# A change to a kernel

A Trainium2 kernel in raw Bass. Each change is traced through the code before it is run; then its result is given, and at the end why.

## The inputs

From the reference program:

~~~python
kernel_name = 'mk_seq_preln_d1_jaxref_r8_2ebc8a'
_drawn_inputs = setup_inputs
def setup_inputs(seed: int=0):
    np.random.seed(seed)
    _w = jnp.asarray
    def _L0_attn_setup():
        import jax, jax.numpy as jnp
        import numpy as np
        HIDDEN = 256
        N_HEADS = 16
        HEAD_DIM = HIDDEN // N_HEADS
        def rotate_half(x):
            x1, x2 = jnp.split(x, 2, axis=-1)
            return jnp.concatenate([-x2, x1], axis=-1)
        key = jax.random.key(seed)
        k0, k1, k2, k3, k4 = jax.random.split(key, 5)
        B, S = (1, 256)
        scale = 1.0 / np.sqrt(HIDDEN)
        return {'hidden_states': jax.random.normal(k0, (B, S, HIDDEN), dtype=jnp.float32), 'Wq': jax.random.normal(k1, (HIDDEN, HIDDEN), dtype=jnp.float32) * scale, 'Wk': jax.random.normal(k2, (HIDDEN, HIDDEN), dtype=jnp.float32) * scale, 'Wv': jax.random.normal(k3, (HIDDEN, HIDDEN), dtype=jnp.float32) * scale, 'Wo': jax.random.normal(k4, (HIDDEN, HIDDEN), dtype=jnp.float32) * scale, 'gate': jnp.zeros((1, N_HEADS, 1, 1), dtype=jnp.float32)}
    _L0_attn_in = _L0_attn_setup()
    def _L0_ffn_setup():
        import jax, jax.numpy as jnp
        import numpy as np
        B, S, D, H = (4, 256, 256, 1024)
        def fwht(x):
            orig_shape = x.shape
            n = orig_shape[-1]
            x = x.reshape(-1, n)
            h = 1
            while h < n:
                xb = x.reshape(-1, n // (2 * h), 2, h)
                a = xb[:, :, 0, :]
                b = xb[:, :, 1, :]
                x = jnp.stack([a + b, a - b], axis=2).reshape(-1, n)
                h *= 2
            scale = jnp.asarray(1.0 / np.sqrt(n), dtype=x.dtype)
            return (x * scale).reshape(orig_shape)
        key = jax.random.key(seed)
        kx, k1, k2, k3 = jax.random.split(key, 4)
        x = jax.random.normal(kx, (B, S, D), dtype=jnp.float32)
        W1 = jax.random.normal(k1, (H, D), dtype=jnp.float32) * (1.0 / np.sqrt(D))
        W2 = jax.random.normal(k2, (D, H), dtype=jnp.float32) * (1.0 / np.sqrt(H))
        W3 = jax.random.normal(k3, (H, D), dtype=jnp.float32) * (1.0 / np.sqrt(D))
        return {'x': x, 'W1': W1, 'W2': W2, 'W3': W3}
    _L0_ffn_in = _L0_ffn_setup()
    _d = {'L0_attn_hidden_states': _L0_attn_in['hidden_states'], 'L0_attn_Wq': _L0_attn_in['Wq'], 'L0_attn_Wk': _L0_attn_in['Wk'], 'L0_attn_Wv': _L0_attn_in['Wv'], 'L0_attn_Wo': _L0_attn_in['Wo'], 'L0_attn_gate': _L0_attn_in['gate'], 'L0_ffn_W1': _L0_ffn_in['W1'], 'L0_ffn_W2': _L0_ffn_in['W2'], 'L0_ffn_W3': _L0_ffn_in['W3']}
    _x0 = _d['L0_attn_hidden_states']
    _d['L0_attn_hidden_states'] = jax.random.normal(jax.random.fold_in(jax.random.key(seed), 1), (4, 256, 256), dtype=_x0.dtype)
    del _x0
    return _d
def setup_inputs(seed=0):
    import zlib
    import numpy as np
    out = dict(_drawn_inputs(seed))
    spreads = {'L0_attn_gate': (0.0, 2.0)}
    factors = {}
    for name, (base, spread) in spreads.items():
        noise = np.random.default_rng([zlib.crc32(name.encode()), seed]).standard_normal(out[name].shape)
        drawn = base * np.exp(spread * noise) if base else spread * noise
        out[name] = jnp.asarray(drawn.astype(out[name].dtype))
    for name, factor in factors.items():
        out[name] = (out[name] * factor).astype(out[name].dtype)
    return out
~~~

## The kernel

This version passes the check below. Parts that the changes do not touch are left out, as marked.

~~~python
from contextlib import ExitStack
import numpy as np
import concourse.bass as bass
from concourse import mybir
F32 = mybir.dt.float32
F32R = mybir.dt.float32r
ALU = mybir.AluOpType
ACT = mybir.ActivationFunctionType
AX = mybir.AxisListType
P = 128
NB, S, D = 4, 256, 256
NH, HD = 16, 16
FF = 1024
TT = S // P
DC = D // P
FC = FF // P
NG = NH // 4
HH = NH // DC
STRIP = 32
VW = HD + 1
MAXROW = 64
EPS = 1e-5
SCALE = HD ** -0.5
C_ID, C_HAD, C_COS, C_SIN, C_MASK = 0, P, 2 * P, 2 * P + S, 2 * P + 2 * S
NCONST = C_MASK + HH
# ... lines 26 to 40 left out
def build(nc, x, wqT, wkT, wvT, woT, gate, w1T, w3T, w2T, const, out):
    with ExitStack() as ctx:
# ... lines 43 to 48 left out
        score_bank = [bank("score_bank0"), bank("score_bank1")]
        exp_bank = [bank("exp_bank0"), bank("exp_bank1")]
        pv_bank = bank("pv_bank")
        misc_bank = [bank("misc_bank0"), bank("misc_bank1")]
        down_bank = bank("down_bank")
        xs = sb("xs", [P, NB, TT, D])
        cst = sb("cst", [P, NCONST])
        ident = cst[:, C_ID:C_ID + P]
        had = cst[:, C_HAD:C_HAD + P]
        cos2 = cst[:, C_COS:C_COS + S].unsqueeze(1).broadcast_to([P, 2, S])
        sin2 = cst[:, C_SIN:C_SIN + S].unsqueeze(1).broadcast_to([P, 2, S])
        mask = cst[:, C_MASK:C_MASK + HH].unsqueeze(2).broadcast_to([P, HH, VW])
        wide_raw = sb("wide_raw", [P, 2, DC, FF])
# ... lines 62 to 67 stand in the diff
        wqkv_lo = sb("wqkv_lo", [P, 3, DC, D], F32R)
        w13_hi = sb("w13_hi", [P, 2, DC, FF], F32R)
        w13_lo = sb("w13_lo", [P, 2, DC, FF], F32R)
        w2_hi = sb("w2_hi", [P, FC, D], F32R)
        w2_lo = sb("w2_lo", [P, FC, D], F32R)
        wo = sb("wo", [P, NG, D])
# ... lines 74 to 79 left out
        hT_hi = sb("hT_hi", [P, DC, S], F32R)
        hT_lo = sb("hT_lo", [P, DC, S], F32R)
        h2T_hi = sb("h2T_hi", [P, DC, S], F32R)
        h2T_lo = sb("h2T_lo", [P, DC, S], F32R)
        prod = sb("prod", [P, 4, 2, S])
# ... lines 85 to 88 left out
        feat = sb("feat", [P, DC, 2, S])
        q_stack = sb("q_stack", [P, NH, S], F32R)
        k_stack = sb("k_stack", [P, NH, S], F32R)
        v_strips = [sb("v_strips0", [P, TT, NH, STRIP]), sb("v_strips1", [P, TT, NH, STRIP])]
        kfT = sb("kfT", [P, TT, D])
        mem = sb("mem", [P, DC, HH, STRIP])
        rowmax = sb("rowmax", [P, TT, NH])
# ... lines 96 to 103 stand in the diff
        inv = sb("inv", [P, 2, STRIP])
        ginv = sb("ginv", [P, 2, STRIP])
        ginv_rows = wide_raw[0:4, 1, :, :]
# ... lines 107 to 118 left out
        (ln_stats, ln_mv, ln_ve, ln_rstd, ln_xn, hT_ps, hT_hi_s, hT_lo_s, h2T_ps, h2T_hi_s, h2T_lo_s) = [
            sem(n) for n in ("ln_stats ln_mv ln_ve ln_rstd ln_xn hT_ps hT_hi_s hT_lo_s h2T_ps h2T_hi_s h2T_lo_s").split()]
# ... lines 121 to 125 left out
        (score_ps, rowmax_s, maxT_ps, nm_hi_s, nm_lo_s, maxrow_in, exp_ps, prob_s, pv_group, att_sb, den_in, den_lin_in,
         inv_s, ginv_s, ginv_row, rden_in, norm_att, norm_lin, comb_s, wo_ps, x2_s) = [sem(n) for n in (
             "score_ps rowmax_s maxT_ps nm_hi_s nm_lo_s maxrow_in exp_ps prob_s pv_group att_sb den_in den_lin_in "
             "inv_s ginv_s ginv_row rden_in norm_att norm_lin comb_s wo_ps x2_s").split()]
# ... lines 130 to 136 stand in the diff
        LN_ORDER.append((1, 0))
        for r in ROUNDS:
# ... lines 139 to 142 left out
        LN = {key: n for n, key in enumerate(LN_ORDER)}
# ... lines 144 to 147 left out
        def _(sp):
            def xv(ap, b):
                return ap[b].rearrange("(t p) d -> p t d", p=P)
# ... lines 151 to 165 left out
            def load_stacks(b, c):
# ... lines 167 to 171 left out
                for m, stack, slots in ((0, q_stack, (0, 1, 0)), (1, k_stack, (0, 0, 1))):
                    for s, half in enumerate(slots):
                        sp.dma_start(stack[HD * s:HD * s + HD, HH * c:HH * c + HH, :].bitcast(F32),
                                     parts[b, half, c, m].rearrange("(h d) n -> d h n", d=HD)).then_inc(stack_in[c], 16)
            def load_max(b):
                for k, (t, ready) in enumerate(((nmT_hi, nm_hi_s), (nmT_lo, nm_lo_s))):
                    sp.wait_ge(ready, b + 1)
                    for tt in range(TT):
                        sp.dma_start(q_stack[MAXROW + k:MAXROW + k + 1, :, tt * P:tt * P + P].bitcast(F32),
# ... lines 181 to 186 stand in the diff
                    if r < 0:
                        load_stacks(0, 0)
                        load_stacks(0, 1)
                if has(r):
                    sp.wait_ge(lin_sb, 2 * (r + 1))
                    if r >= 1:
# ... lines 193 to 198 stand in the diff
                if has(r):
                    sp.wait_ge(att_sb, 2 * (r + 1))
# ... lines 201 to 229 stand in the diff
                act.dma_start(wo[STRIP * j:STRIP * j + HD, :, :],
                              woT.rearrange("(g j e) n -> j e g n", j=4, e=HD)[j]).then_inc(wo_in, 16)
            act.wait_ge(wqkv_in, 48)
            act.activation(wqkv_hi[:], wqkv_raw, ACT.Copy).then_inc(wqkv_hi_s, 1)
# ... lines 234 to 243 left out
            def evac_v(b):
                act.wait_ge(v_ps, b + 1)
                if b < 2:
                    act.wait_ge(v_const, 4)
                else:
                    act.wait_ge(pv_group, NG * (b - 1))
                act.activation(v_strips[b % 2][:, :, :, 0:HD],
                               misc_bank[0][:].rearrange("p t (h e) -> p t h e", e=HD), ACT.Copy).then_inc(v_sb, 1)
            def exp_elu(b):
                act.wait_ge(neg_s, b + 1)
                act.activation(elu, elu, ACT.Exp).then_inc(elu_s, 1)
            def evac_kfT(b):
                act.wait_ge(kfT_ps, b + 1)
# ... lines 257 to 279 stand in the diff
            def evac_att(b, u):
                act.wait_ge(pv_group, NG * b + 2 * u + 2)
                if b >= 1:
                    act.wait_ge(wo_ps, b)
                act.activation(att[:, 2 * u:2 * u + 2, :], pv_bank[:], ACT.Copy).then_inc(att_sb, 1)
            def evac_h2T(b):
                act.wait_ge(h2T_ps, b + 1)
# ... lines 287 to 352 stand in the diff
            pool.memset(wo[:], 0.0).then_inc(wo_zero, 1)
            pool.memset(q_stack[:].bitcast(F32), 0.0).then_inc(stack_zero, 1)
            def ln_power(n):
                if n == 0:
                    pool.wait_ge(mhalf_set, 1)
                pool.wait_ge(ln_ve, n + 1)
                if n >= 1:
                    pool.wait_ge(ln_xn, TT * n)
                pool.tensor_tensor(rstd[:], var_eps[:], mhalf[:], ALU.pow).then_inc(ln_rstd, 1)
            def rope_sums(b):
# ... lines 363 to 365 left out
                    pool.wait_ge(part_lo_s, b)
                pool.wait_ge(rope_prod, 4 * b + 2)
# ... lines 368 to 375 stand in the diff
                pool.tensor_tensor(hid_lo[:, n % 3, :], ffn_work[n % 3], hid_hi[:, n % 3, :].bitcast(F32),
                                   ALU.subtract).then_inc(hid_lo_s, 1)
            def norm_linear(b):
# ... lines 379 to 381 left out
                pool.tensor_tensor(v, v, rden[:, 1, :], ALU.mult).then_inc(norm_lin, 1)
            ln_power(0)
            ln_power(1)
            pool.memset(k_stack[:].bitcast(F32), 0.0).then_inc(k_zero, 1)
            pool.wait_ge(k_zero, 1)
# ... lines 387 to 405 stand in the diff
                dve.memset(v_strips[k][:], 0.0).then_inc(v_const, 1)
            dve.memset(mem[:], 0.0).then_inc(mem_zero, 1)
# ... lines 408 to 410 left out
            def ln_statistics(n):
# ... lines 412 to 440 left out
            def low_h2T(b):
                dve.wait_ge(h2T_hi_s, b + 1)
                dve.tensor_tensor(h2T_lo[:], misc_bank[0][:], h2T_hi[:].bitcast(F32), ALU.subtract).then_inc(h2T_lo_s, 1)
            def row_maxima(b, heads):
                for h in heads:
                    n = NH * b + h
                    dve.wait_ge(score_ps, n + 1)
# ... lines 448 to 462 stand in the diff
                    dve.wait_ge(parts_out, 32 * b)
                dve.tensor_tensor(part_lo[:], roped[:], part_hi[:].bitcast(F32), ALU.subtract).then_inc(part_lo_s, 1)
# ... lines 465 to 485 left out
            def normalise(b):
                dve.wait_ge(rden_in, 32 * (b + 1))
                dve.wait_ge(den_in, 16 * (b + 1))
                v = att[:].rearrange("p g n -> p (g n)")
                dve.tensor_tensor(v, v, rden[:, 0, :], ALU.mult).then_inc(norm_att, 1)
                dve.wait_ge(norm_att, b + 1)
                dve.wait_ge(norm_lin, b + 1)
                dve.tensor_tensor(att[:], att[:], lin, ALU.add).then_inc(comb_s, 1)
            def first_residual(b):
                dve.wait_ge(wo_ps, b + 1)
                dve.tensor_tensor(xs[:, b], xs[:, b], misc_bank[1][:], ALU.add).then_inc(x2_s, 1)
            def low_max(b):
# ... lines 498 to 513 stand in the diff
                if b == 0:
                    dve.wait_ge(gate_s, 3)
                else:
                    dve.wait_ge(ginv_s, 2 * b)
                dve.reciprocal(inv[:], den[:]).then_inc(inv_s, 1)
                dve.wait_ge(inv_s, b + 1)
                if b >= 1:
                    dve.wait_ge(ginv_row, 32 * b)
                for k in range(2):
                    dve.tensor_scalar(ginv[:, k, :], inv[:, k, :], gate2[:, k:k + 1], None, ALU.mult).then_inc(ginv_s, 1)
            def second_residual(b):
# ... lines 525 to 544 stand in the diff
            dve.wait_ge(wqkv_hi_s, 1)
            ln_normalise(0)
            dve.tensor_tensor(wqkv_lo[:], wqkv_raw, wqkv_hi[:].bitcast(F32), ALU.subtract).then_inc(wqkv_lo_s, 1)
# ... lines 548 to 598 stand in the diff
            def claim(bank):
                if bank.name in free:
                    pe.wait_ge(*free[bank.name])
                return bank
            def three(out_ap, lhs, rhs, start, stop, **kw):
                pe.matmul(out_ap, lhs[0], rhs[0], start=start, stop=False, **kw)
                pe.matmul(out_ap, lhs[0], rhs[1], start=False, stop=False, **kw)
                return pe.matmul(out_ap, lhs[1], rhs[0], start=False, stop=stop, **kw)
            def transpose_rows(n):
                which, b = LN_ORDER[n]
                done, reader = ((hT_ps, hT_lo_s), (h2T_ps, h2T_lo_s))[which - 1]
                if n == 0:
                    pe.wait_ge(const_in, 16)
                pe.wait_ge(ln_xn, TT * (n + 1))
                bank = claim(misc_bank[0])
                for c in range(DC):
                    for tt in range(TT):
# ... lines 616 to 644 stand in the diff
                    if h % HH == 0:
                        pe.wait_ge(stack_in[h // HH], 96 * (b + 1))
                    bank = claim(score_bank[h % 2])
                    for tt in range(TT):
                        mm = pe.matmul(bank[:, tt, :], q_stack[0:MAXROW, h, tt * P:tt * P + P], k_stack[0:MAXROW, h, :],
                                       start=True, stop=True)
                    mm.then_inc(score_ps, 1)
# ... lines 652 to 658 stand in the diff
                if h == 0:
                    pe.wait_ge(maxrow_in, 64 * (b + 1))
                bank = claim(exp_bank[h % 2])
                for tt in range(TT):
                    mm = pe.matmul(bank[:, tt, :], k_stack[:, h, tt * P:tt * P + P], q_stack[:, h, :],
                                   start=True, stop=True)
                mm.then_inc(exp_ps, 1)
                free[bank.name] = (prob_s, NH * b + h + 1)
            def product_v(b, g):
# ... lines 668 to 670 left out
                bank = claim(pv_bank) if g % 2 == 0 else pv_bank
                for tt in range(TT):
                    for j in range(4):
                        h = 4 * g + j
                        mm = pe.matmul(bank[STRIP * j:STRIP * j + STRIP, g % 2, :], v_strips[b % 2][:, tt, h, :],
# ... lines 676 to 682 stand in the diff
                    for c in range(DC):
# ... lines 684 to 689 stand in the diff
                for c in range(DC):
                    for tt in range(TT):
                        mm = pe.matmul(bank[:, c, 0:HH * VW], kfT[:, tt, c * P:c * P + P],
                                       v_strips[b % 2][:, tt, HH * c:HH * c + HH, 0:VW],
# ... lines 694 to 736 stand in the diff
                pe.wait_ge(hid_hi_s, n + 1)
                pe.wait_ge(hid_lo_s, n + 1)
                bank = claim(down_bank) if c == 0 else down_bank
                for tt in range(TT):
                    rows = slice(tt * P, tt * P + P)
                    mm = three(bank[:, tt, :], (hid_hi[:, n % 3, rows], hid_lo[:, n % 3, rows]),
                               (w2_hi[:, c, :], w2_lo[:, c, :]), c == 0 and tt == 0, c == FC - 1,
# ... lines 744 to 804 stand in the diff
    from concourse.bass_utils import run_bass_kernel_spmd
    def turned(w):
        return np.ascontiguousarray(np.asarray(w).T)
    gates = np.ascontiguousarray(np.repeat(np.asarray(L0_attn_gate).reshape(NG, 4).T.reshape(NH, 1), P // NH, axis=0))
# ... lines 809 to 821 left out
~~~

## The check

Each version is built for the chip and then run in the instruction-level simulator with its race detector on. The run must end, and the outputs must be finite and agree with the reference within bounds. A version can fail by a data race, a semaphore race, a deadlock, NaN or inf, wrong values, a read of memory that it has not written, or a refusal by the build. The simulator fills memory that was never written with NaN and refuses most reads of bytes that still belong to an earlier tile.

## Change 1, to the kernel above

~~~diff
--- before.py
+++ after.py
@@ -62,6 +62,7 @@
         narrow_raw = sb("narrow_raw", [P, 2048])
         wqkv_raw = narrow_raw[:, 0:3 * DC * D].rearrange("p (m c n) -> p m c n", m=3, c=DC)
         w2_raw = narrow_raw[:, :].rearrange("p (c n) -> p c n", c=FC)
+        w2_b = wide_raw[:, 1, :, :].rearrange("p c (k n) -> p (c k) n", n=D)
         rden = narrow_raw[:, :].rearrange("p (k n) -> p k n", k=2)
         ffn_work = [wide_raw[:, 0, 0, 256 * k:256 * k + 256] for k in range(3)]
         wqkv_hi = sb("wqkv_hi", [P, 3, DC, D], F32R)
@@ -96,8 +97,6 @@
         nmT_hi = sb("nmT_hi", [TT * NH, P], F32R)
         nmT_lo = sb("nmT_lo", [TT * NH, P], F32R)
         prob = sb("prob", [P, 8, TT, S])
-        w2_a = prob[:, 0:4, :, :].rearrange("p a b n -> p (a b) n")
-        w2_b = prob[:, 4:8, :, :].rearrange("p a b n -> p (a b) n")
         att = sb("att", [P, NG, S])
         lin = wide_raw[:, 0, 1, :].rearrange("p (g n) -> p g n", g=NG)
         den = sb("den", [P, 2, STRIP])
@@ -130,7 +129,12 @@
         (up_ps, tanh_s, gated_s, hid_s, hid_hi_s, hid_lo_s, down_ps, y_s, y_out) = [sem(n) for n in (
             "up_ps tanh_s gated_s hid_s hid_hi_s hid_lo_s down_ps y_s y_out").split()]
         block = ctx.enter_context(nc.Block())
-        ROUNDS = range(-1, NB + 1)
+        ROUNDS = range(-1, NB + 2)
+        LAST = FC * NB
+        def chunk(b, c):
+            return FC * b + c if 0 <= b < NB else None
+        def chunk_bank(n):
+            return (exp_bank if n % FC >= 6 else score_bank)[n % 2]
         def has(b):
             return 0 <= b < NB
         LN_ORDER = []
@@ -181,6 +185,9 @@
                                      t[tt * NH:tt * NH + NH, :].bitcast(F32)).then_inc(maxrow_in, 16)
             def den_rows(src, k, signal):
                 sp.dma_start(den[:, k, :], src[HD:P:STRIP].rearrange("p g n -> p (g n)")).then_inc(signal, 16)
+            def store(b):
+                sp.wait_ge(y_s, b + 1)
+                sp.dma_start(xv(out, b), xs[:, b]).then_inc(y_out, 16)
             for r in ROUNDS:
                 if has(r + 1):
                     write_parts(r + 1)
@@ -193,6 +200,8 @@
                         sp.wait_ge(inv_s, r)
                     den_rows(lin, 1, den_lin_in)
                     load_max(r)
+                if has(r - 2):
+                    store(r - 2)
                 if has(r) and has(r + 1):
                     load_stacks(r + 1, 0)
                     load_stacks(r + 1, 1)
@@ -201,29 +210,26 @@
                     den_rows(att, 0, den_in)
                     sp.wait_ge(ginv_s, 2 * (r + 1))
                     if r == 0:
-                        sp.wait_ge(w13_lo_s, 1)
+                        sp.wait_ge(w2_lo_s, 1)
                     else:
                         sp.wait_ge(rden_in, 32 * r)
                     for k in range(2):
                         sp.dma_start(ginv_rows[:, k, :], ginv[:, k, :]).then_inc(ginv_row, 16)
                     sp.wait_ge(ginv_row, 32 * (r + 1))
                     if r == 0:
-                        sp.wait_ge(had_ps, 4)
+                        sp.wait_ge(fly, 6)
                     else:
                         sp.wait_ge(norm_lin, r)
                         sp.wait_ge(norm_att, r)
                     for k in range(2):
                         sp.dma_start(rden[:, k, :],
                                      ginv_rows[:, k, :].unsqueeze(1).broadcast_to([4, STRIP, NG * S])).then_inc(rden_in, 16)
-                if has(r - 1):
-                    sp.wait_ge(y_s, r)
-                    sp.dma_start(xv(out, r - 1), xs[:, r - 1]).then_inc(y_out, 16)
             sp.wait_ge(y_out, 16 * NB)
             sp.wait_ge(parts_out, 32 * NB)
         @block.scalar
         def _(act):
+            act.dma_start(cst[:], const).then_inc(const_in, 16)
             act.dma_start(wqkv_raw[:, 2], wvT.rearrange("(c p) n -> p c n", p=P)).then_inc(wqkv_in, 16)
-            act.dma_start(cst[:], const).then_inc(const_in, 16)
             act.dma_start(gcol[:], gate).then_inc(gate_in, 16)
             act.wait_ge(wo_zero, 1)
             for j in range(4):
@@ -257,23 +263,20 @@
                 if b >= 1:
                     act.wait_ge(mem_ps, b)
                 act.activation(kfT[:], misc_bank[0][:], ACT.Copy).then_inc(kfT_sb, 1)
-            def evac_lin(b):
-                for u in range(2):
-                    act.wait_ge(lin_ps, 2 * b + u + 1)
-                    if b == 0:
-                        act.wait_ge(w13_lo_s, 1)
-                    else:
-                        act.wait_ge(comb_s, b)
-                    act.activation(lin[:, 2 * u:2 * u + 2, :], misc_bank[u][:], ACT.Copy).then_inc(lin_sb, 1)
+            def evac_lin(b, u):
+                act.wait_ge(lin_ps, 2 * b + u + 1)
+                if b == 0:
+                    act.wait_ge(w13_lo_s, 1)
+                else:
+                    act.wait_ge(comb_s, b)
+                act.activation(lin[:, 2 * u:2 * u + 2, :], misc_bank[u][:], ACT.Copy).then_inc(lin_sb, 1)
             def split_max(b):
                 act.wait_ge(maxT_ps, b + 1)
                 if b >= 1:
                     act.wait_ge(maxrow_in, 64 * b)
-                act.activation(nmT_hi[:], misc_bank[1][0:TT * NH, 0, 0:P], ACT.Copy, scale=-1.0).then_inc(nm_hi_s, 1)
+                act.activation(nmT_hi[:], pv_bank[0:TT * NH, 0, 0:P], ACT.Copy, scale=-1.0).then_inc(nm_hi_s, 1)
             def exp_head(b, h):
                 act.wait_ge(exp_ps, NH * b + h + 1)
-                if b == 0 and h == 0:
-                    act.wait_ge(w2_lo_s, 1)
                 if NH * b + h >= 8:
                     act.wait_ge(pv_group, (NH * b + h - 8) // 4 + 1)
                 act.activation(prob[:, h % 8], exp_bank[h % 2][:], ACT.Exp, scale=SCALE).then_inc(prob_s, 1)
@@ -287,66 +290,80 @@
                 if b >= 1:
                     act.wait_ge(up_ps, FC * b)
                 act.activation(h2T_hi[:], misc_bank[0][:], ACT.Copy).then_inc(h2T_hi_s, 1)
-            def ffn_tanh(b, c):
-                n = FC * b + c
+            def ffn_tanh(n):
                 act.wait_ge(up_ps, n + 1)
                 if n == 0:
                     act.wait_ge(w13_lo_s, 1)
                 if n >= 3:
                     act.wait_ge(hid_hi_s, n - 2)
                     act.wait_ge(hid_lo_s, n - 2)
-                act.activation(ffn_work[n % 3], score_bank[c % 2][:, 0, :], ACT.Tanh, scale=0.5).then_inc(tanh_s, 1)
-            def split_hid(b, c):
-                n = FC * b + c
+                act.activation(ffn_work[n % 3], chunk_bank(n)[:, 0, :], ACT.Tanh, scale=0.5).then_inc(tanh_s, 1)
+            def split_hid(n):
                 act.wait_ge(hid_s, n + 1)
                 if n >= 3:
                     act.wait_ge(down_ps, n - 2)
                 act.activation(hid_hi[:, n % 3, :], ffn_work[n % 3], ACT.Copy).then_inc(hid_hi_s, 1)
+            def ffn_step(n):
+                if n is not None:
+                    if n < LAST:
+                        ffn_tanh(n)
+                    if 1 <= n <= LAST:
+                        split_hid(n - 1)
             def split_wide():
                 act.wait_ge(w13_in, 32)
                 act.activation(w13_hi[:], wide_raw[:], ACT.Copy).then_inc(w13_hi_s, 1)
-            def prepare_w2():
+            def gate_exponential():
                 act.wait_ge(gate_in, 16)
                 act.activation(gexp[:], gcol[:], ACT.Exp, scale=-1.0).then_inc(gate_exp, 1)
-                for u, src in enumerate((score_bank[0], score_bank[1], exp_bank[0], exp_bank[1])):
-                    act.wait_ge(had_ps, u + 1)
-                    act.activation(w2_a[:, 2 * u:2 * u + 2, :], src[:], ACT.Copy, scale=1.0 / 64).then_inc(had_sb, 1)
+            def evac_hadamard(u):
+                act.wait_ge(had_ps, u + 1)
+                act.activation(w2_raw[:, 2 * u:2 * u + 2, :], score_bank[u % 2][:], ACT.Copy, scale=1.0 / 64).then_inc(had_sb, 1)
+            def split_w2():
                 act.wait_ge(fly, 6)
                 act.activation(w2_hi[:], w2_b, ACT.Copy).then_inc(w2_hi_s, 1)
             evac_hT(0)
             for r in ROUNDS:
+                ffn_step(chunk(r - 2, 6))
                 if has(r + 1):
+                    evac_v(r + 1)
                     split_parts(r + 1)
-                    evac_v(r + 1)
                 if r < 0:
                     split_wide()
-                if has(r):
-                    evac_lin(r)
+                    gate_exponential()
+                if has(r):
+                    evac_lin(r, 0)
+                ffn_step(chunk(r - 2, 7))
+                if has(r):
                     split_max(r)
+                    evac_lin(r, 1)
                 if has(r - 1):
                     evac_h2T(r - 1)
-                    for c in range(4):
-                        ffn_tanh(r - 1, c)
-                        split_hid(r - 1, c)
+                ffn_step(chunk(r - 1, 0))
+                ffn_step(chunk(r - 1, 1))
                 for g in range(NG):
                     if has(r):
-                        for h in range(4 * g, 4 * g + 4):
-                            exp_head(r, h)
-                        if g == 2:
+                        exp_head(r, 4 * g)
+                        exp_head(r, 4 * g + 1)
+                    ffn_step(chunk(r - 1, 2 + g))
+                    if r == 0:
+                        evac_hadamard(g)
+                    if has(r):
+                        exp_head(r, 4 * g + 2)
+                        exp_head(r, 4 * g + 3)
+                    if g == 0 and has(r + 1):
+                        exp_elu(r + 1)
+                    if g == 2:
+                        if has(r):
                             evac_att(r, 0)
-                    if has(r - 1):
-                        ffn_tanh(r - 1, 4 + g)
-                        split_hid(r - 1, 4 + g)
-                    if g == 1 and has(r + 1):
-                        exp_elu(r + 1)
+                        if has(r + 1):
+                            evac_kfT(r + 1)
                 if has(r):
                     evac_att(r, 1)
-                if has(r + 1):
-                    evac_kfT(r + 1)
                 if has(r + 2):
                     evac_hT(r + 2)
-                if r < 0:
-                    prepare_w2()
+                if r == 0:
+                    split_w2()
+            ffn_step(LAST)
         @block.gpsimd
         def _(pool):
             pool.memset(mhalf[:], -0.5).then_inc(mhalf_set, 1)
@@ -368,8 +385,9 @@
                 pool.tensor_tensor(roped[:, 0], prod[:, 0], prod[:, 1], ALU.subtract).then_inc(rope_sum, 1)
                 pool.wait_ge(rope_prod, 4 * b + 4)
                 pool.tensor_tensor(roped[:, 1], prod[:, 2], prod[:, 3], ALU.add).then_inc(rope_sum, 1)
-            def hid_low(b, c):
-                n = FC * b + c
+            def hid_low(n):
+                if n is None or n < 0:
+                    return
                 pool.wait_ge(hid_hi_s, n + 1)
                 if n >= 3:
                     pool.wait_ge(down_ps, n - 2)
@@ -387,19 +405,25 @@
             pool.memset(k_stack[MAXROW:MAXROW + 2].bitcast(F32), 1.0).then_inc(stack_zero, 1)
             pool.wait_ge(stack_zero, 2)
             rope_sums(0)
-            for r in ROUNDS:
-                if has(r + 1) and r >= 0:
+            pool.wait_ge(w13_hi_s, 1)
+            pool.tensor_tensor(w13_lo[:], wide_raw[:], w13_hi[:].bitcast(F32), ALU.subtract).then_inc(w13_lo_s, 1)
+            for r in range(0, NB + 2):
+                hid_low(chunk(r - 2, 5))
+                if has(r + 1):
                     rope_sums(r + 1)
-                if r < 0:
-                    pool.wait_ge(w13_hi_s, 1)
-                    pool.tensor_tensor(w13_lo[:], wide_raw[:], w13_hi[:].bitcast(F32), ALU.subtract).then_inc(w13_lo_s, 1)
                 if has(r - 1):
                     norm_linear(r - 1)
+                if not has(r):
+                    hid_low(chunk(r - 2, 6))
+                if has(r - 1):
                     ln_power(LN[(2, r - 1)])
-                    for c in range(FC):
-                        hid_low(r - 1, c)
-                if has(r + 2) and r >= 0:
-                    ln_power(LN[(1, r + 2)])
+                if has(r):
+                    hid_low(chunk(r - 2, 6))
+                hid_low(chunk(r - 2, 7))
+                for c in range(5):
+                    hid_low(chunk(r - 1, c))
+                    if c == 2 and has(r + 2):
+                        ln_power(LN[(1, r + 2)])
         @block.vector
         def _(dve):
             for k in range(2):
@@ -448,15 +472,15 @@
                     if h == 0 and b >= 1:
                         dve.wait_ge(maxT_ps, b)
                     dve.tensor_reduce(rowmax[:, :, h], score_bank[h % 2][:], AX.X, ALU.max).then_inc(rowmax_s, 1)
-            def rope_products(b):
+            def rope_product(b, k):
                 if b == 0:
                     dve.wait_ge(const_in, 16)
                 else:
                     dve.wait_ge(rope_sum, 2 * b)
                     dve.wait_ge(feat_s, b)
                 dve.wait_ge(qk_ps, 2 * (b + 1))
-                for k, (c, table) in enumerate(((0, cos2), (1, sin2), (1, cos2), (0, sin2))):
-                    dve.tensor_tensor(prod[:, k], misc_bank[c][:], table, ALU.mult).then_inc(rope_prod, 1)
+                c, table = ((0, cos2), (1, sin2), (1, cos2), (0, sin2))[k]
+                dve.tensor_tensor(prod[:, k], misc_bank[c][:], table, ALU.mult).then_inc(rope_prod, 1)
             def low_parts(b):
                 dve.wait_ge(part_hi_s, b + 1)
                 if b >= 1:
@@ -498,16 +522,17 @@
                 dve.wait_ge(nm_hi_s, b + 1)
                 if b >= 1:
                     dve.wait_ge(maxrow_in, 64 * b)
-                dve.scalar_tensor_tensor(out=nmT_lo[:], in0=misc_bank[1][0:TT * NH, 0, 0:P], scalar=-1.0,
+                dve.scalar_tensor_tensor(out=nmT_lo[:], in0=pv_bank[0:TT * NH, 0, 0:P], scalar=-1.0,
                                          in1=nmT_hi[:].bitcast(F32), op0=ALU.mult, op1=ALU.subtract).then_inc(nm_lo_s, 1)
-            def ffn_gate(b, c):
-                n = FC * b + c
+            def ffn_gate(n):
+                if n is None:
+                    return
                 work = ffn_work[n % 3]
                 dve.wait_ge(tanh_s, n + 1)
-                dve.scalar_tensor_tensor(out=work, in0=work, scalar=1.0, in1=score_bank[c % 2][:, 0, :],
+                dve.scalar_tensor_tensor(out=work, in0=work, scalar=1.0, in1=chunk_bank(n)[:, 0, :],
                                          op0=ALU.add, op1=ALU.mult).then_inc(gated_s, 1)
                 dve.wait_ge(gated_s, n + 1)
-                dve.tensor_tensor(work, work, score_bank[c % 2][:, 1, :], ALU.mult).then_inc(hid_s, 1)
+                dve.tensor_tensor(work, work, chunk_bank(n)[:, 1, :], ALU.mult).then_inc(hid_s, 1)
             def reciprocals(b):
                 dve.wait_ge(den_in, 16 * (b + 1))
                 dve.wait_ge(den_lin_in, 16 * (b + 1))
@@ -525,20 +550,22 @@
                 dve.wait_ge(down_ps, FC * (b + 1))
                 dve.wait_ge(ln_xn, TT * (LN[(2, b)] + 1))
                 dve.tensor_tensor(xs[:, b], xs[:, b], down_bank[:], ALU.add).then_inc(y_s, 1)
-            def prepare_weights():
+            def gate_weights():
                 dve.wait_ge(gate_exp, 1)
                 dve.tensor_scalar(gsum[:], gexp[:], 1.0, None, ALU.add).then_inc(gate_s, 1)
                 dve.wait_ge(gate_s, 1)
                 dve.reciprocal(gate2[:, 1:2], gsum[:]).then_inc(gate_s, 1)
                 dve.wait_ge(gate_s, 2)
                 dve.tensor_scalar(gate2[:, 0:1], gate2[:, 1:2], -1.0, 1.0, ALU.mult, ALU.add).then_inc(gate_s, 1)
+            def butterflies():
                 dve.wait_ge(had_sb, 4)
-                for s, (src, dst) in enumerate(((w2_a, w2_b), (w2_b, w2_a), (w2_a, w2_b))):
+                for s, (src, dst) in enumerate(((w2_raw, w2_b), (w2_b, w2_raw), (w2_raw, w2_b))):
                     if s >= 1:
                         dve.wait_ge(fly, 2 * s)
                     i, o = (v.rearrange("p (o k i) n -> p o k (i n)", k=2, i=4 >> s) for v in (src, dst))
                     for k, op in enumerate((ALU.add, ALU.subtract)):
                         dve.tensor_tensor(o[:, :, k], i[:, :, 0], i[:, :, 1], op).then_inc(fly, 1)
+            def low_w2():
                 dve.wait_ge(w2_hi_s, 1)
                 dve.tensor_tensor(w2_lo[:], w2_b, w2_hi[:].bitcast(F32), ALU.subtract).then_inc(w2_lo_s, 1)
             ln_statistics(0)
@@ -548,51 +575,54 @@
             low_hT(0)
             ln_statistics(1)
             for r in ROUNDS:
-                if has(r):
-                    row_maxima(r, range(0, 4))
-                if has(r + 1):
-                    rope_products(r + 1)
-                if has(r):
-                    row_maxima(r, range(4, 8))
-                if has(r + 1):
-                    low_parts(r + 1)
-                if has(r - 1):
-                    normalise(r - 1)
-                if has(r):
-                    row_maxima(r, range(8, 12))
+                for h in range(NH):
+                    if has(r):
+                        row_maxima(r, (h,))
+                    if h == 1 and has(r - 1):
+                        reciprocals(r - 1)
+                    if 4 <= h < 8 and has(r + 1):
+                        rope_product(r + 1, h - 4)
+                    if h == 8:
+                        ffn_gate(chunk(r - 2, 6))
+                    if h == 11 and has(r - 1):
+                        normalise(r - 1)
+                    if h == 12 and has(r + 1):
+                        low_parts(r + 1)
+                if not has(r):
+                    ffn_gate(chunk(r - 2, 7))
                 if has(r - 1):
                     first_residual(r - 1)
                     ln_statistics(LN[(2, r - 1)])
                 if has(r):
-                    row_maxima(r, range(12, 16))
+                    ffn_gate(chunk(r - 2, 7))
                 if has(r - 1):
                     ln_normalise(LN[(2, r - 1)])
-                    low_h2T(r - 1)
                 if has(r):
                     low_max(r)
                 if has(r - 1):
-                    for c in range(4):
-                        ffn_gate(r - 1, c)
+                    low_h2T(r - 1)
+                ffn_gate(chunk(r - 1, 0))
+                ffn_gate(chunk(r - 1, 1))
+                if has(r - 2):
+                    second_residual(r - 2)
                 for g in range(NG):
                     if g == 0 and has(r + 1):
                         negative_part(r + 1)
-                    if has(r - 1):
-                        ffn_gate(r - 1, 4 + g)
-                    if g == 2 and has(r + 1):
+                    ffn_gate(chunk(r - 1, 2 + g))
+                    if g == 0 and has(r + 2) and r >= 0:
+                        ln_statistics(LN[(1, r + 2)])
+                    if g == 1 and has(r + 1):
                         features(r + 1)
-                if has(r + 2) and r >= 0:
-                    ln_statistics(LN[(1, r + 2)])
-                if has(r - 1):
-                    second_residual(r - 1)
+                if r == 0:
+                    gate_weights()
+                    butterflies()
                 if has(r + 1):
                     memory_strips(r + 1)
                 if has(r + 2):
                     ln_normalise(LN[(1, r + 2)])
                     low_hT(r + 2)
-                if r < 0:
-                    prepare_weights()
-                if has(r):
-                    reciprocals(r)
+                if r == 0:
+                    low_w2()
         @block.tensor
         def _(pe):
             free = {}
@@ -616,29 +646,30 @@
                         mm = pe.transpose(bank[:, c, tt * P:tt * P + P], xn[:, tt, c * P:c * P + P], ident)
                 mm.then_inc(done, 1)
                 free[bank.name] = (reader, b + 1)
-            def project_qk(b):
-                if b == 0:
-                    pe.wait_ge(wqkv_hi_s, 1)
-                    pe.wait_ge(wqkv_lo_s, 1)
-                pe.wait_ge(hT_hi_s, b + 1)
-                pe.wait_ge(hT_lo_s, b + 1)
-                for c in range(DC):
-                    bank = claim(misc_bank[c])
-                    for m in range(2):
-                        for k in range(DC):
-                            cols = slice(c * P, c * P + P)
-                            mm = three(bank[:, m, :], (wqkv_hi[:, m, k, cols], wqkv_lo[:, m, k, cols]),
-                                       (hT_hi[:, k, :], hT_lo[:, k, :]), k == 0, k == DC - 1)
+            def project_qk(b, part):
+                if part == 0:
+                    if b == 0:
+                        pe.wait_ge(wqkv_hi_s, 1)
+                        pe.wait_ge(wqkv_lo_s, 1)
+                    pe.wait_ge(hT_hi_s, b + 1)
+                    pe.wait_ge(hT_lo_s, b + 1)
+                c, m = divmod(part, 2)
+                bank = claim(misc_bank[c]) if m == 0 else misc_bank[c]
+                cols = slice(c * P, c * P + P)
+                for k in range(DC):
+                    mm = three(bank[:, m, :], (wqkv_hi[:, m, k, cols], wqkv_lo[:, m, k, cols]),
+                               (hT_hi[:, k, :], hT_lo[:, k, :]), k == 0, k == DC - 1)
+                if m == 1:
                     mm.then_inc(qk_ps, 1)
-                    free[bank.name] = (rope_prod, 4 * (b + 1))
-            def project_v(b):
-                bank = claim(misc_bank[0])
-                for tt in range(TT):
-                    rows = slice(tt * P, tt * P + P)
-                    for k in range(DC):
-                        mm = three(bank[:, tt, :], (hT_hi[:, k, rows], hT_lo[:, k, rows]),
-                                   (wqkv_hi[:, 2, k, :], wqkv_lo[:, 2, k, :]), k == 0, k == DC - 1)
-                mm.then_inc(v_ps, 1)
+                free[bank.name] = (rope_prod, 4 * (b + 1))
+            def project_v(b, tt):
+                bank = claim(misc_bank[0]) if tt == 0 else misc_bank[0]
+                rows = slice(tt * P, tt * P + P)
+                for k in range(DC):
+                    mm = three(bank[:, tt, :], (hT_hi[:, k, rows], hT_lo[:, k, rows]),
+                               (wqkv_hi[:, 2, k, :], wqkv_lo[:, 2, k, :]), k == 0, k == DC - 1)
+                if tt == TT - 1:
+                    mm.then_inc(v_ps, 1)
                 free[bank.name] = (v_sb, b + 1)
             def scores(b, heads):
                 for h in heads:
@@ -652,7 +683,7 @@
                     free[bank.name] = (rowmax_s, NH * b + h + 1)
             def transpose_max(b):
                 pe.wait_ge(rowmax_s, NH * (b + 1))
-                bank = claim(misc_bank[1])
+                bank = claim(pv_bank)
                 pe.transpose(bank[0:TT * NH, 0, 0:P], rowmax[:].rearrange("p t h -> p (t h)"), ident).then_inc(maxT_ps, 1)
                 free[bank.name] = (nm_lo_s, b + 1)
             def shifted_scores(b, h):
@@ -676,7 +707,7 @@
                                        prob[:, h % 8, tt, :], start=(tt == 0), stop=(tt == TT - 1))
                 mm.then_inc(pv_group, 1)
                 free[bank.name] = (att_sb, 2 * b + g // 2 + 1)
-            def memory(b):
+            def transpose_features(b):
                 pe.wait_ge(feat_s, b + 1)
                 bank = claim(misc_bank[0])
                 for tt in range(TT):
@@ -684,6 +715,7 @@
                         mm = pe.transpose(bank[:, tt, c * P:c * P + P], feat[:, c, 1, tt * P:tt * P + P], ident)
                 mm.then_inc(kfT_ps, 1)
                 free[bank.name] = (kfT_sb, b + 1)
+            def memory(b):
                 pe.wait_ge(kfT_sb, b + 1)
                 pe.wait_ge(v_sb, b + 1)
                 bank = claim(misc_bank[1])
@@ -694,43 +726,49 @@
                                        start=(tt == 0), stop=(tt == TT - 1))
                 mm.then_inc(mem_ps, 1)
                 free[bank.name] = (mem_sb, 2 * (b + 1))
-            def read_memory(b):
+            def read_memory(b, c):
                 pe.wait_ge(mem_sb, 2 * (b + 1))
-                for c in range(DC):
-                    bank = claim(misc_bank[c])
-                    for u in range(2):
-                        mm = pe.matmul(bank[:, u, :], mem[:, c, 4 * u:4 * u + 4, :].rearrange("p h e -> p (h e)"),
-                                       feat[:, c, 0, :], start=True, stop=True)
-                    mm.then_inc(lin_ps, 1)
-                    free[bank.name] = (lin_sb, 2 * b + c + 1)
-            def project_out(b):
-                if b == 0:
-                    pe.wait_ge(wo_in, 64)
-                pe.wait_ge(comb_s, b + 1)
-                bank = claim(misc_bank[1])
-                for tt in range(TT):
-                    for g in range(NG):
-                        mm = pe.matmul(bank[:, tt, :], att[:, g, tt * P:tt * P + P], wo[:, g, :],
-                                       start=(g == 0), stop=(g == NG - 1))
-                mm.then_inc(wo_ps, 1)
+                bank = claim(misc_bank[c])
+                for u in range(2):
+                    mm = pe.matmul(bank[:, u, :], mem[:, c, 4 * u:4 * u + 4, :].rearrange("p h e -> p (h e)"),
+                                   feat[:, c, 0, :], start=True, stop=True)
+                mm.then_inc(lin_ps, 1)
+                free[bank.name] = (lin_sb, 2 * b + c + 1)
+            def project_out(b, part):
+                tt, half = divmod(part, 2)
+                if part == 0:
+                    if b == 0:
+                        pe.wait_ge(wo_in, 64)
+                    pe.wait_ge(comb_s, b + 1)
+                bank = claim(misc_bank[1]) if part == 0 else misc_bank[1]
+                for g in (2 * half, 2 * half + 1):
+                    mm = pe.matmul(bank[:, tt, :], att[:, g, tt * P:tt * P + P], wo[:, g, :],
+                                   start=(g == 0), stop=(g == NG - 1))
+                if part == 3:
+                    mm.then_inc(wo_ps, 1)
                 free[bank.name] = (x2_s, b + 1)
-            def ffn_up(b, c):
-                if c == 0:
+            def ffn_up(n, m):
+                if n is None or n >= LAST:
+                    return
+                b, c = divmod(n, FC)
+                if m == 0 and c == 0:
                     if b == 0:
                         pe.wait_ge(w13_hi_s, 1)
                         pe.wait_ge(w13_lo_s, 1)
                     pe.wait_ge(h2T_hi_s, b + 1)
                     pe.wait_ge(h2T_lo_s, b + 1)
-                bank = claim(score_bank[c % 2])
+                bank = claim(chunk_bank(n)) if m == 0 else chunk_bank(n)
                 cols = slice(c * P, c * P + P)
-                for m in range(2):
-                    for k in range(DC):
-                        mm = three(bank[:, m, :], (w13_hi[:, m, k, cols], w13_lo[:, m, k, cols]),
-                                   (h2T_hi[:, k, :], h2T_lo[:, k, :]), k == 0, k == DC - 1)
-                mm.then_inc(up_ps, 1)
-                free[bank.name] = (hid_s, FC * b + c + 1)
-            def ffn_down(b, c):
-                n = FC * b + c
+                for k in range(DC):
+                    mm = three(bank[:, m, :], (w13_hi[:, m, k, cols], w13_lo[:, m, k, cols]),
+                               (h2T_hi[:, k, :], h2T_lo[:, k, :]), k == 0, k == DC - 1)
+                if m == 1:
+                    mm.then_inc(up_ps, 1)
+                free[bank.name] = (hid_s, n + 1)
+            def ffn_down(n):
+                if n < 0:
+                    return
+                b, c = divmod(n, FC)
                 if n == 0:
                     pe.wait_ge(w2_hi_s, 1)
                     pe.wait_ge(w2_lo_s, 1)
@@ -744,61 +782,77 @@
                                skip_group_check=True)
                 mm.then_inc(down_ps, 1)
                 free[bank.name] = (y_s, b + 1)
-            def ffn(b, c):
-                if c < FC:
-                    ffn_up(b, c)
-                if c >= 2:
-                    ffn_down(b, c - 2)
-            def hadamard():
-                pe.wait_ge(w2_in, 16)
-                for u, bank in enumerate((score_bank[0], score_bank[1], exp_bank[0], exp_bank[1])):
-                    for k in range(2):
-                        mm = pe.matmul(bank[:, k, :], had, w2_raw[:, 2 * u + k, :], start=True, stop=True)
-                    mm.then_inc(had_ps, 1)
-                    free[bank.name] = (had_sb, u + 1)
+            def ffn_step(n):
+                if n is not None:
+                    ffn_up(n, 0)
+                    ffn_up(n, 1)
+                    ffn_down(n - 2)
+            def hadamard(u):
+                if u == 0:
+                    pe.wait_ge(w2_in, 16)
+                bank = claim(score_bank[u % 2])
+                for k in range(2):
+                    mm = pe.matmul(bank[:, k, :], had, w2_raw[:, 2 * u + k, :], start=True, stop=True)
+                mm.then_inc(had_ps, 1)
+                free[bank.name] = (had_sb, u + 1)
             transpose_rows(0)
             for r in ROUNDS:
-                if has(r):
-                    scores(r, range(0, 4))
-                if has(r + 1):
-                    project_qk(r + 1)
-                if has(r):
-                    scores(r, range(4, 8))
-                if has(r + 1):
-                    project_v(r + 1)
-                if has(r):
-                    scores(r, range(8, 12))
-                if has(r - 1):
-                    project_out(r - 1)
-                if has(r):
-                    read_memory(r)
-                    scores(r, range(12, 16))
+                early = chunk(r - 2, 6)
+                for h in range(NH):
+                    if has(r):
+                        scores(r, (h,))
+                    if h < 4 and has(r + 1):
+                        project_qk(r + 1, h)
+                    if h in (8, 9) and has(r + 1):
+                        project_v(r + 1, h - 8)
+                    if h == 4:
+                        ffn_up(early, 0)
+                    if h == 5:
+                        ffn_up(early, 1)
+                    if h == 6 and early is not None:
+                        ffn_down(early - 2)
+                    if h == 11 and not has(r):
+                        ffn_step(chunk(r - 2, 7))
+                    if h >= 12 and has(r - 1):
+                        project_out(r - 1, h - 12)
+                if has(r):
+                    read_memory(r, 0)
+                    ffn_step(chunk(r - 2, 7))
+                    transpose_max(r)
+                    read_memory(r, 1)
                 if has(r - 1):
                     transpose_rows(LN[(2, r - 1)])
-                if has(r):
-                    transpose_max(r)
-                if has(r - 1):
-                    for c in range(4):
-                        ffn(r - 1, c)
+                ffn_step(chunk(r - 1, 0))
+                ffn_step(chunk(r - 1, 1))
                 for g in range(NG):
+                    n = chunk(r - 1, 2 + g)
                     if has(r):
-                        for h in range(4 * g, 4 * g + 4):
-                            shifted_scores(r, h)
+                        shifted_scores(r, 4 * g)
+                    ffn_up(n, 0)
+                    if has(r):
+                        shifted_scores(r, 4 * g + 1)
+                    ffn_up(n, 1)
+                    if r == 0:
+                        hadamard(g)
+                    if has(r):
+                        shifted_scores(r, 4 * g + 2)
+                    if n is not None:
+                        ffn_down(n - 2)
+                    if has(r):
+                        shifted_scores(r, 4 * g + 3)
                         if g >= 1:
                             product_v(r, g - 1)
-                    if has(r - 1):
-                        ffn(r - 1, 4 + g)
+                    if has(r + 1):
+                        if g == 2:
+                            transpose_features(r + 1)
+                        if g == 3:
+                            memory(r + 1)
                 if has(r):
                     product_v(r, NG - 1)
-                if has(r - 1):
-                    ffn(r - 1, FC)
-                    ffn(r - 1, FC + 1)
-                if has(r + 1):
-                    memory(r + 1)
                 if has(r + 2):
                     transpose_rows(LN[(1, r + 2)])
-                if r < 0:
-                    hadamard()
+            ffn_step(LAST)
+            ffn_step(LAST + 1)
 def kernel(L0_attn_hidden_states, L0_attn_Wq, L0_attn_Wk, L0_attn_Wv, L0_attn_Wo, L0_attn_gate,
            L0_ffn_W1, L0_ffn_W2, L0_ffn_W3):
     import concourse.bacc as bacc
~~~

### Trace

1. The diff, in order.
 - `w2_b` moves to `wide_raw[:, 1]`; `w2_a` is replaced by `w2_raw` (`narrow_raw`); neither aliases `prob` now.
 - `ROUNDS` gains round 5; `chunk`, `chunk_bank`, `LAST` = 32 appear. Chunks 6 and 7 use `exp_bank` and run one round later.
 - SP: `store(r - 2)`; the r == 0 waits become `w2_lo_s` 1 and `fly` 6.
 - ACT: const DMA first; `evac_lin` split in two; `split_max` reads `pv_bank`; the `w2_lo_s` wait in `exp_head` goes; `ffn_step`; Hadamard evacuation in round 0.
 - Pool: `hid_low(n)` reordered around `rope_sums`, `norm_linear`, `ln_power`.
 - DVE: rope products one by one, reciprocals a round later, delayed gates and `second_residual`, butterflies in round 0.
 - PE: matching split of projections, `transpose_max` into `pv_bank`, the `memory` split, and tail steps 32 and 33.

2. Does the first butterfly overwrite `wide_raw[:, 1]` while Pool reads it for `w13_lo`? DVE waits `had_sb` 4. ACT raises that in `evac_hadamard(3)`, after `evac_lin(0, 0)` waited `w13_lo_s` 1. `split_wide` is older on ACT, and `w13_lo_s` itself follows `w13_hi_s`. Ordered. `lin` and `ffn_work` use index 0 of `wide_raw`, so they share no bytes with `w2_b`.

3. `w2_raw` is both Hadamard input and output. ACT writes slices 2u, 2u+1 after `had_ps` u+1, whose matmuls read just those slices. PE's later reads are at 2u+2 and up. Butterfly stages wait `fly` 2 and 4 before swapping direction; stage 3 reads `w2_raw` and ends with `fly` 6. SP writes `rden` over it after `fly` 6. The first Hadamard read follows `w2_in` 16. Both views are eight slices of 256, 2048 floats, so the shapes match.

4. `ginv_rows` covers partitions 0 to 3 of all of `w2_b`. SP waits `w2_lo_s` 1; `low_w2` waits `w2_hi_s` 1, so the ACT read is over as well. Could that wait cycle? `low_w2` ends DVE round 0 and needs `had_sb`, `mem_ps`, and the LN of batch 2, none of which needs SP's tail. `load_stacks(1, ...)` stands before the tail, so scores(1, 0..1) run, `reciprocals(0)` follows at h == 1, and `ginv_s` reaches 2. `gate_s` 3 was reached at the end of DVE round 0.

5. Removing the `exp_head` wait: `prob` carries no weights now, and slot reuse keeps its `pv_group` wait. Head 8 waits 1; head 16 waits 3, which is `product_v(0, 2)`. The old bytes are dead.

6. Bank claims. In round r, chunk 6 of r-2 takes `exp_bank[0]`, claiming `prob_s` of head 14 of r-1; chunk 7 takes `exp_bank[1]`. `shifted_scores(r, 0)` then claims `hid_s` of chunk 6. Chunks 2 to 5 use score banks, while heads between `ffn_up(n, 0)` and `ffn_up(n, 1)` use exp banks; neither group is disturbed. Hadamard 0 and 1 claim `rowmax_s`, 2 and 3 claim `had_sb` 1 and 2, and scores(1, 0) claims `had_sb` 3.

7. `pv_bank`: `transpose_max(r)` claims `att_sb` 2r from `evac_att(r-1, 1)`. ACT reads, then DVE after `nm_hi_s`, and `product_v(r, 0)` claims `nm_lo_s` r+1. The two readers are serial, so the bank collision the Trainium skill's PSUM page describes for two engines in one bank and quadrant cannot arise. The product's `start` matmul resets the bits.

8. `misc_bank` 0: rope products, V, lin 0, h2T, kfT, hT, each claimed through its reader. Bank 1: rope, `project_out`, lin 1, memory. The parts of `project_qk`, `project_v` and `project_out` claim only on the first part; between parts only score banks are written. In `project_out`, part 0 is g 0, 1 and part 1 is g 2, 3, so start and stop stay at g 0 and 3.

9. Is there a cycle in middle round r = 2? ACT opens with tanh 6 and split 5: PE gives `up_ps` 7 at h = 5, and `hid_s` 6 came from round 1. DVE gates 6 at h = 8. Pool lowers 5, sums rope after the h 4..7 products, and does `norm_linear(1)`. DVE normalises at h = 11; PE waits `comb_s` only at h = 12. ACT's `evac_v(3)` needs V at h = 8, 9, which claims `rope_prod` 16. `split_parts(3)` comes next, and DVE meets it at h = 12. `evac_lin(2, 0)` then waits `comb_s` 2. PE does lin 0 and up 7, and down 5 has both halves. ACT tanh 7 and split 6 use the gate already done. Pool's `ln_power` stands before `hid_low(6)`, so DVE's normalisation is served. No cycle.

10. Do `h2T_hi` and `h2T_lo` still serve chunk 7? `evac_h2T(1)` waits `up_ps` 8, which includes chunk 7 of batch 0, issued before the new transposes. `low_h2T` follows `h2T_hi_s`, so it inherits that wait.

11. Down accumulation: `ffn_step` of chunk 0 splits the old chunk 7 on ACT, PE's chunk 1 step does down 7, and DVE `second_residual(r-2)` waits `down_ps` 8(r-1) after gate 1. PE's down 0 comes after shifted head 2 and claims `y_s` r-1. SP's `load_max(r)` precedes its `store(r-2)`, so shifted scores never wait for the store. Three-slot reuse holds: tanh n waits both splits of n-3, and splits wait down n-3.

12. Rounds without `has(r)`. Round 4: PE does step 7 at h = 11, DVE gates 7 before `first_residual(3)`, and Pool does 6 before `ln_power`. Split 6 needs gate 6 (h = 8), and `norm_linear(3)` stands ahead of it; `comb_s` is reached. Round 5: chunks 30, 31; PE does down 28, 29, then 30, 31 in the tail. ACT `ffn_step(32)` splits 31; Pool has 29, 30, 31; `down_ps` reaches 32, `y_s` 4, and `y_out` 64.

13. Reciprocals and `den`: `den_rows(lin)` of r waits `inv_s` r, raised at h = 1 of DVE round r; the `den` att row follows on SP. `ginv` overwrites wait `ginv_row` 32b. `evac_lin` waits `comb_s`, past the old `lin` reads. Nothing is left open.

14. LN order: the append lines inside `for r in ROUNDS` are left out. By the calls, sequence (1,0), (1,1), (1,2), (2,0), (1,3), (2,1)... is unchanged, and round 5 makes no LN call. Pool's `ln_power` follows that order, and in round r it needs DVE's g == 0 statistics after `hid_low` of chunk 2, whose split is at ACT g == 1. The order is met. The inner waits of `features` and `negative_part` are left out too; `features` stays after `read_memory(r)` on PE, with `elu_s` raised from ACT g == 0 before DVE's g == 1 need.

15. Weighing: no printed access is left unordered and no wait is unreachable. The riskiest new access is the butterfly write into `wide_raw[:, 1]`, closed by `dve.wait_ge(had_sb, 4)` behind ACT's `act.wait_ge(w13_lo_s, 1)`. The forecast is a pass, with a remaining doubt in the unprinted helper bodies.

Verdict before the run: it passes the check (chance of passing: 85 in 100).

### Result

The version passed the check.

## Why change 1 passed

A near version deadlocked:

~~~text
DeadlockException: Deadlock detected!
simulate(): machine quiescent with 43 timeline(s) still parked — deadlock:
  core 0 I-1018: parked on SemWait { wait: SyncWait { sync_type: semaphore, id: 157, ant_name: Some("score_ps"), wait_mode: sem_ge_imm, wait_value: Some(6), wait_reg: None }, receive_overhead_ns: 7 }
  core 0 I-1673: parked on SemWait { wait: SyncWait { sync_type: semaphore, id: 141, ant_name: Some("rope_prod"), wait_mode: sem_ge_imm, wait_value: Some(8), wait_reg: None }, receive_overhead_ns: 29 }
~~~

From that version to this one:

~~~diff
--- before.py
+++ after.py
@@ -324,8 +324,7 @@
             evac_hT(0)
             for r in ROUNDS:
+                ffn_step(chunk(r - 2, 6))
                 if has(r + 1):
                     evac_v(r + 1)
-                ffn_step(chunk(r - 2, 6))
-                if has(r + 1):
                     split_parts(r + 1)
                 if r < 0:
@@ -582,7 +581,7 @@
                     if h == 1 and has(r - 1):
                         reciprocals(r - 1)
-                    if 5 <= h < 9 and has(r + 1):
-                        rope_product(r + 1, h - 5)
-                    if h == 9:
+                    if 4 <= h < 8 and has(r + 1):
+                        rope_product(r + 1, h - 4)
+                    if h == 8:
                         ffn_gate(chunk(r - 2, 6))
                     if h == 11 and has(r - 1):
@@ -805,11 +804,11 @@
                     if h < 4 and has(r + 1):
                         project_qk(r + 1, h)
-                    if h in (4, 5) and has(r + 1):
-                        project_v(r + 1, h - 4)
-                    if h == 6:
+                    if h in (8, 9) and has(r + 1):
+                        project_v(r + 1, h - 8)
+                    if h == 4:
                         ffn_up(early, 0)
-                    if h == 7:
+                    if h == 5:
                         ffn_up(early, 1)
-                    if h == 8 and early is not None:
+                    if h == 6 and early is not None:
                         ffn_down(early - 2)
                     if h == 11 and not has(r):
~~~

The place that could most easily break is round 0, where PE interleaves head scores with the projections of batch 1. After `project_qk(1, ...)`, `misc_bank[0]` is freed by `(rope_prod, 4 * (b + 1))`, which is 8. `project_v(1, 0)` claims that bank.

DVE raises `rope_prod` only between row maxima, and `row_maxima` first runs `dve.wait_ge(score_ps, n + 1)`.

In the near version PE had issued scores 0 to 4 (`score_ps` 5) when `project_v` at h = 4 waited for `rope_prod` 8. DVE's first product stood at h = 5, behind the maximum of head 5, which waits for `score_ps` 6. PE issues that score only after `project_v`. The two parked waits, `score_ps` 6 and `rope_prod` 8, are this cycle; I-1018 and I-1673 fit DVE and PE.

Here `if h in (8, 9) and has(r + 1)` puts V after score 8. DVE's products at `4 <= h < 8` need at most `score_ps` 8, so `rope_prod` reaches 8. Scores 8 and 9 claim `rowmax_s` 7 and 8, the maxima of heads 6 and 7, which DVE reaches without V.

The deciding rule comes from the code: each queue meets its waits in program order, so the claim must follow every score its release needs.

On a chip. No chip run of this version is shown, and a pass in the simulator leaves that open.

The trace in hindsight. The forecast was right. Step 9 decided it: V at h = 8, 9 against products at h 4..7, with `rope_prod` 16 for batch 3. It did not set DVE's `score_ps` waits against PE's claim, the edge that closed the near version's cycle, and it traced r = 2, not round 0.

Step 6 is false for round 5: "In round r, chunk 6 of r-2 takes `exp_bank[0]`, claiming `prob_s` of head 14 of r-1". In round 5 no batch 4 exists; chunk 30 claims `hid_s` 23, left by chunk 22. This is harmless. Step 8 is loose on one point: `project_qk` does not claim only on its first part, but at part 0 and again at part 2, once for each bank.

Step 14 rested on left-out `LN_ORDER` lines and inner waits. The pass settles for the simulator that they form no deadlock or reported race.

To carry over. When work that claims a PSUM bank is interleaved per head with scores, count the highest score the releasing engine must see before it frees the bank, and check that the claiming queue issues that score before the claim.
